# A change to a kernel

A Trainium2 kernel in Tile for eight cores. Each change is traced through the code before it is run; then its result is given, and at the end why.

## The inputs

From the reference program:

~~~python
kernel_name = 'mk_decoder_postln_d1_seqx_r4_d3e54d'
~~~

The reference program's inputs, by name, type and shape, before any split over the cores:

~~~text
x: bfloat16 [8, 256, 512]
ctx_2048: bfloat16 [8, 256, 512]
L0_attn_Wi: bfloat16 [512, 512]
L0_attn_Wf: bfloat16 [512, 512]
L0_attn_Wg: bfloat16 [512, 512]
L0_attn_w_norm: bfloat16 [512]
L0_attn_Wo: bfloat16 [512, 512]
L0_xattn_w: bfloat16 [512]
L0_xattn_u: bfloat16 [512]
L0_ffn_w_gate_up: bfloat16 [2816, 512]
L0_ffn_w_down: bfloat16 [512, 1408]
~~~

## The kernel

This version passes the check below.

~~~python
import concourse.bass as bass
import concourse.tile as tile
from concourse import mybir
BF = mybir.dt.bfloat16
FP16 = mybir.dt.float16
FP = mybir.dt.float32
ALU = mybir.AluOpType
ACT = mybir.ActivationFunctionType
AX = mybir.AxisListType
ALL = ("core_a", "core_b", "hbm")
NEG = -1.0e38
MAGIC = 1536.0
QMAX = 127.0
ORDER = """
spin xTp table0 wf0p xT wf1p wf0 wm0 pf10 wf1 pf00 wm1 wi0p wi1p wm2 wi0 pf01 s3 r3 pf11 wi1 wr1 wr0
wc1 pi00 wr2 wc0 gf0 pv m4 pi01 gf1 wd0 wg0p gi0 wc2 wd1 pm vT wg1p wg0 nw hB0 uw pi10 wd2 hA0 wg1
pi11 hs0 wcon pg00 gi1 pg01 m5a hB1 wo1p gg0 hc m5 wo0p hA1 wo10 xg0 pb pg10 wo01 wo11 sq0 hs1 pg11
wo00 ws0p gg1 va0 po0 s4 tv0 ws0 r4 rv0 xg1 sq1 table1 ws1p xp0 va1 cTp tv1 po1 a0bn rv1 ws1 a0ag
wr3 a0v a0nm a0pw xp1 cT x10 wc3 a1bn wd3 +5 pk0 a1ag kd0 a1v a1nm a1pw +2 ws2p os0 x11 ws2 +3 pk1
bc arrive d0 kd1 oc ea0 aa0 os1 ed0 A0 pB0 ra0 d1 qs0 ps0 ea1 rr0 aa1 ed1 pc qc den0 A1 rvv0 pB1 nu0
ld0 qs1 rd0 ra1 y0 ps1 +27 py0 b0bn rr1 b0ag b0v den1 b0pw b0nm rvv1 ld1 x20 nu1 rd1 am0 table2 y1
sx0 +14 py1 rx0 qx0 er0 qc0_ b1bn pq0 qT0 b1ag +2 G00 b1v b1nm b1pw U00 x21 sl00 G01 uc00 am1 h00
G02 sl01 sx1 rx1 U02 er1 qx1 hm00 sl02 G03 qc1_ h02 pq1 hm02 sl03 U03 qT1 U01 uc03 h03 G11 uc01 U11
h01 hm03 sl11 G10 uc11 hm01 h11 U10 m20 sl10 uh0 sh0 G12 rh0 rq02 rq01 rq00 h10 U12 sl12 cl02 cl01
hm10 ph01 uc12 cl00 G13 hm11 ev01 h12 ph00 sl13 ph02 ev00 U13 ev02 hm12 pd01 h13 hm13 pd00 m21 uh1
sh1 rh1 rq11 pd02 rq12 rq10 cl11 cl12 cl10 ph11 xf0 ph12 ev11 c0bn ev12 +2 pd11 c0ag c0v c0nm c0pw
ph10 o0 ev10 send0 +3 pd10 pd12 xf1 c1s2 c1nm c1t c1v c1pw o1 send1
"""
PLACE = """
spin@PE xTp@PE table0@ACT wf0p@PE xT@DVE wf1p@PE wf0@DVE wm0@DVE pf10@PE wf1@DVE pf00@PE wm1@DVE
wi0p@PE wi1p@PE wm2@DVE wi0@ACT pf01@PE s3@DVE r3@DVE pf11@PE wi1@ACT wr1@DVE wr0@POOL wc1@DVE
pi00@PE wr2@POOL wc0@DVE gf0@ACT pv@PE m4@DVE pi01@PE gf1@ACT wd0@POOL wg0p@PE gi0@ACT wc2@DVE
wd1@POOL pm@PE vT@DVE wg1p@PE wg0@ACT nw@DVE hB0@DVE uw@POOL pi10@PE wd2@POOL hA0@DVE wg1@ACT
pi11@PE hs0@DVE wcon@POOL pg00@PE gi1@ACT pg01@PE m5a@ACT hB1@DVE wo1p@PE gg0@ACT hc@DVE m5@DVE
wo0p@PE hA1@POOL wo10@ACT xg0@DVE pb@PE pg10@PE wo01@DVE wo11@ACT sq0@POOL hs1@DVE pg11@PE wo00@ACT
ws0p@PE gg1@ACT va0@PE po0@PE s4@DVE tv0@DVE ws0@ACT r4@DVE rv0@POOL xg1@DVE sq1@DVE table1@ACT
ws1p@PE xp0@DVE va1@PE cTp@PE tv1@DVE po1@PE a0bn@DVE rv1@POOL ws1@ACT a0ag@DVE wr3@ACT a0v@DVE
a0nm@DVE a0pw@POOL xp1@DVE cT@ACT x10@POOL wc3@DVE a1bn@DVE wd3@POOL pk0@PE a1ag@DVE kd0@ACT a1v@DVE
a1nm@DVE a1pw@POOL ws2p@PE os0@DVE x11@POOL ws2@ACT pk1@PE bc@POOL d0@DVE kd1@ACT oc@DVE ea0@DVE
aa0@ACT os1@DVE ed0@ACT A0@ACT pB0@DVE ra0@ACT d1@POOL qs0@DVE ps0@DVE ea1@ACT rr0@ACT aa1@DVE
ed1@ACT pc@DVE qc@DVE den0@DVE A1@ACT rvv0@DVE pB1@DVE nu0@POOL ld0@ACT qs1@DVE rd0@ACT ra1@ACT
y0@DVE ps1@DVE py0@PE b0bn@DVE rr1@ACT b0ag@DVE b0v@DVE den1@DVE b0pw@POOL b0nm@DVE rvv1@DVE ld1@ACT
x20@DVE nu1@POOL rd1@ACT am0@DVE table2@ACT y1@DVE sx0@DVE py1@PE rx0@DVE qx0@DVE er0@DVE qc0_@DVE
b1bn@DVE pq0@PE qT0@DVE b1ag@DVE G00@PE b1v@DVE b1nm@DVE b1pw@POOL U00@PE x21@DVE sl00@ACT G01@PE
uc00@ACT am1@DVE h00@POOL G02@PE sl01@ACT sx1@DVE rx1@DVE U02@PE er1@DVE qx1@POOL hm00@DVE sl02@ACT
G03@PE qc1_@DVE h02@DVE pq1@PE hm02@DVE sl03@ACT U03@PE qT1@DVE U01@PE uc03@ACT h03@POOL G11@PE
uc01@ACT U11@PE h01@POOL hm03@DVE sl11@ACT G10@PE uc11@ACT hm01@DVE h11@POOL U10@PE m20@DVE sl10@ACT
uh0@DVE sh0@DVE G12@PE rh0@DVE rq02@DVE rq01@ACT rq00@POOL h10@DVE U12@PE sl12@ACT cl02@POOL
cl01@DVE hm10@DVE ph01@PE uc12@ACT cl00@DVE G13@PE hm11@DVE ev01@ACT h12@POOL ph00@PE sl13@ACT
ph02@PE ev00@DVE U13@PE ev02@ACT hm12@DVE pd01@PE h13@DVE hm13@DVE pd00@PE m21@DVE uh1@DVE sh1@DVE
rh1@DVE rq11@DVE pd02@PE rq12@POOL rq10@ACT cl11@DVE cl12@DVE cl10@POOL ph11@PE xf0@DVE ph12@PE
ev11@ACT c0bn@DVE ev12@ACT pd11@PE c0ag@DVE c0v@DVE c0nm@DVE c0pw@POOL ph10@PE o0@DVE ev10@ACT
send0@POOL pd10@PE pd12@PE xf1@DVE c1s2@ACT c1nm@DVE c1t@DVE c1v@DVE c1pw@POOL o1@POOL send1@POOL
"""
STATS = {'a0': 'bn', 'a1': 'bn', 'b0': 'bn', 'b1': 'bn', 'c0': 'bn'}
def input_shard_spec():
    return {
        "x": (ALL, None, None),
        "ctx_2048": (ALL, None, None),
        "L0_ffn_w_gate_up": (ALL, None),
        "L0_ffn_w_down": (ALL, None),
    }
def kernel(tc, ins, outs):
    nc = tc.nc
    x, ctx = ins["x"], ins["ctx_2048"]
    wi, wf, wg, wo = (ins["L0_attn_" + n] for n in ("Wi", "Wf", "Wg", "Wo"))
    wn, ww, wu = ins["L0_attn_w_norm"], ins["L0_xattn_w"], ins["L0_xattn_u"]
    w1, w2 = ins["L0_ffn_w_gate_up"], ins["L0_ffn_w_down"]
    out = outs[0]
    V, S, G, T = nc.vector, nc.scalar, nc.gpsimd, nc.tensor
    with (
        tc.sbuf_pool(name="const", bufs=1) as cp,
        tc.psum_pool(name="pmm", bufs=5) as pmm,
        tc.psum_pool(name="ptp", bufs=2) as ptp,
        tc.psum_pool(name="psm", bufs=1) as psm,
        tc.sbuf_pool(name="work", bufs=2) as wp,
    ):
        def rows(w):
            return w.rearrange("(t p) d -> p t d", p=128)
        xt = cp.tile([128, 2, 512], BF, name="xt")
        raw = {n: cp.tile([128, 4, 512], BF, name="raw" + n) for n in "figo"}
        w1r = cp.tile([128, 3, 512], BF, name="w1r")
        w2r = cp.tile([128, 768], BF, name="w2r")
        ct_ = cp.tile([128, 2, 512], BF, name="ct_")
        vec = cp.tile([12, 128], BF, name="vec")
        A, B = nc.sync.dma_start, nc.scalar.dma_start
        def half(nm, w, h):
            return dict(out=raw[nm][:, 2 * h : 2 * h + 2, :], in_=rows(w[h * 256 : (h + 1) * 256, :]))
        A(out=xt[:], in_=rows(x[0]))
        B(**half("f", wf, 0))
        A(**half("f", wf, 1))
        B(out=w1r[:, 0:2, :], in_=rows(w1[0:256, :]))
        A(out=w1r[0:96, 2, :], in_=w1[256:352, :])
        B(**half("i", wi, 0))
        A(**half("i", wi, 1))
        B(**half("g", wg, 0))
        A(**half("g", wg, 1))
        for k, w in enumerate((wn, ww, wu)):
            A(out=vec[4 * k : 4 * k + 4, :], in_=w[:].rearrange("(t p) -> t p", p=128))
        A(out=w2r[0:64, :], in_=w2[:, 0:768])
        A(out=w2r[64:128, 0:640], in_=w2[:, 768:1408])
        A(out=raw["o"][:], in_=rows(wo[:, :]))
        A(out=ct_[:], in_=rows(ctx[0]))
        ops = {}
        class Op:
            pass
        ENGINE = dict(e.split("@") for e in PLACE.split())
        def op(name, eng, ns, deps, fn, take=None, free=(), at=0, two=1):
            o = Op()
            o.alts = dict(zip(eng.split("/"), ns if isinstance(ns, tuple) else (ns,)))
            o.eng = ENGINE.get(name, eng.split("/")[0])
            o.name, o.fn, o.take, o.free, o.at, o.two = name, fn, take, free, at, two
            o.deps = [d for d in deps if d]
            ops[name] = o
        t_ = {}
        def W2(name, tag, shape, dt):
            t_[name] = wp.tile(shape, dt, tag=tag, name=tag)
            return t_[name]
        def psum(pool, name, shape, dt):
            p = dict(mm=pmm, tp=ptp, sm=psm)[pool]
            t_[name] = p.tile(shape, dt, tag=name if pool == "sm" else pool, name=name)
            return t_[name]
        smt = psm.tile([128, 512], FP, name="smt")
        spun, va, pb = smt[:, 0:256], [smt[:, 256:257], smt[:, 272:273]], smt[:, 288:289]
        pv, pm = smt[:, 304:316], smt[0:1, 384:512]
        def evac(name, dst, src):
            (V.tensor_copy if ops[name].eng == "DVE" else S.copy)(dst, src)
        def affine(name, dst, src, scale, bias):
            e = ops[name].eng
            if e == "ACT":
                S.activation(dst, src, ACT.Copy, bias=bias, scale=scale)
            else:
                (V if e == "DVE" else G).tensor_scalar(dst, src, scale, bias, ALU.mult, ALU.add)
        def pair(name, dst, a, b, f):
            (V if ops[name].eng == "DVE" else G).tensor_tensor(dst, a, b, f)
        def clip(name, a):
            e = V if ops[name].eng == "DVE" else G
            e.tensor_scalar(a, a, MAGIC + QMAX, MAGIC - QMAX, ALU.min, ALU.max)
        def flat(a):
            return a.rearrange("p a b -> p (a b)")
        def tpose(dst_psum, src, idt):
            p = src.shape[0]
            T.transpose(dst_psum, src, idt[0:p, 0:p])
        def absmax(dst, src):
            V.tensor_reduce(dst, src, AX.X, ALU.max, apply_absolute_value=True)
        def ident(dt, name):
            i = cp.tile([128, 128], dt, name=name)
            G.memset(i[:], 1.0)
            G.affine_select(
                out=i[:], in_=i[:], compare_op=ALU.is_equal, fill=0.0,
                base=0, pattern=[[-1, 128]], channel_multiplier=1,
            )
            return i
        def const(shape, dt, name, value, eng=None):
            t = cp.tile(shape, dt, name=name)
            (eng or V).memset(t[:], value)
            return t
        warm = const([128, 256], BF, "warm", 0.0)
        idb = ident(BF, "idb")
        idh = ident(FP16, "idh")
        ones = const([128, 1], BF, "ones", 1.0)
        onesh = const([128, 1], FP16, "onesh", 1.0)
        one1 = const([1, 1], BF, "one1", 1.0)
        mhalf = const([128, 1], FP, "mhalf", -0.5)
        c40 = const([128, 1], FP, "c40", 40.0)
        m3 = const([128, 3], FP, "m3", 1.0)
        V.memset(w2r[64:128, 640:768], 0.0)
        s3, r3 = (cp.tile([128, 3], FP, name=n) for n in ("s3", "r3"))
        s4, r4 = (cp.tile([128, 1], FP, name=n) for n in ("s4", "r4"))
        wh = cp.tile([128, 3, 512], FP16, name="wh")
        wh2 = cp.tile([128, 768], FP16, name="wh2")
        m4 = cp.tile([128, 1], BF, name="m4")
        m5a = cp.tile([1, 128], BF, name="m5a")
        m5 = cp.tile([1, 2, 64], BF, name="m5")
        xT = cp.tile([128, 4, 256], BF, name="xT")
        cT = cp.tile([128, 4, 256], BF, name="cT")
        vT = cp.tile([128, 12], FP, name="vT")
        nw = cp.tile([128, 4], FP, name="nw")
        uw = cp.tile([128, 4], FP, name="uw")
        WT = {nm: cp.tile([128, 4, 512], BF, name="wT" + nm) for nm in "fig"}
        WT["o"] = cp.tile([128, 4, 512], FP16, name="wTo")
        wsend = cp.tile([128, 2112], BF, name="wsend")
        wrecv = cp.tile([128, 8, 2112], BF, name="wrecv")
        orecv = [cp.tile([128, 8, 512], BF, name=f"orecv{c}") for c in range(2)]
        W = 130
        def scan_tiles(nm, dt0, dt1, dto):
            d0 = [None] * 2
            d1 = [None] * 2
            o = [None] * 2
            for c in range(2):
                d0[c] = cp.tile([128, 4, W], dt0, name=f"{nm}d0{c}") if dt0 else None
                d1[c] = cp.tile([128, 4, W], dt1, name=f"{nm}d1{c}")
                o[c] = cp.tile([128, 4 * W + 4], dto, name=f"{nm}o{c}")
                if dt0:
                    G.memset(d0[c][:, :, 0:2], 0.0)
                G.memset(d1[c][:, :, 0:2], NEG if nm == "o" else 0.0)
            return d0, d1, o
        hA, hB, hO = scan_tiles("h", FP, FP, FP16)
        _, oB, oO = scan_tiles("o", None, FP, FP)
        pA, pB, pO = scan_tiles("p", FP, BF, BF)
        _, qB, qO = scan_tiles("q", None, BF, BF)
        wcon = cp.tile([128, 4, W], FP, name="wcon")
        G.memset(wcon[:, :, 0:1], NEG)
        G.memset(wcon[:, :, 1:2], 0.0)
        def cur(o):
            return o[:, 1 : 1 + 4 * W].rearrange("p (a b) -> p a b", a=4)[:, :, 2:W]
        def prev(o):
            return o[:, 2 : 2 + 4 * W].rearrange("p (a b) -> p a b", a=4)[:, :, 0:128]
        def last(o):
            return o[:, 1 : 1 + 4 * W].rearrange("p (a b) -> p a b", a=4)[:, :, W - 1 : W]
        def scan(o, a, b, init, op0, op1):
            V.tensor_tensor_scan(o[:, 1 : 1 + 4 * W], flat(a[:]), flat(b[:]), init, op0, op1)
        def data(t):
            return t[:, :, 2:W]
        def turn(name, dep, at, src, dst, eng, ns, cold):
            def tp():
                p = psum("tp", name + "p", [128, 4, 256], BF)
                for c in range(2):
                    for k in range(4):
                        tpose(p[:, k, c * 128 : (c + 1) * 128], src[:, c, k * 128 : (k + 1) * 128], idb)
            op(name + "p", "PE", 856 if cold else 530, dep, tp, take="tp", at=at)
            op(name, eng, ns, [name + "p"],
               lambda: evac(name, dst[:], t_[name + "p"][:]), free=(name + "p",))
        op("spin", "PE", 2135, [], lambda: spin(10), at=0)
        turn("xT", ["spin"], 2650, xt, xT, "DVE", 598, True)
        turn("cT", [], 11600, ct_, cT, "ACT/DVE", (904, 598), False)
        def spin(n, after=None):
            if after:
                a = t_[after][:]
                a = a[:, 0, 0:1] if len(a.shape) == 3 else a[:, 0:1]
                w = {FP: mhalf, BF: ones, FP16: onesh}[a.dtype]
                T.matmul(smt[0:1, 352:353], w[:], a, start=True, stop=True)
            for _ in range(int(n)):
                T.matmul(spun, warm[:, 0:128], warm[:], start=True, stop=True)
        def wtrans(nm, h, at, eng):
            key = f"w{nm}{h}"
            def tp():
                p = psum("tp", key + "p", [128, 4, 256], BF)
                for e in range(2):
                    for k in range(4):
                        tpose(
                            p[:, k, e * 128 : (e + 1) * 128],
                            raw[nm][:, 2 * h + e, k * 128 : (k + 1) * 128], idb,
                        )
            op(key + "p", "PE", 856 if key == "wf0" else 640 if key == "wf1" else 530, [], tp, take="tp", at=at)
            op(key, eng, (904, 598) if eng[0] == "A" else (598, 904), [key + "p"],
               lambda: evac(key, WT[nm][:, :, h * 256 : (h + 1) * 256], t_[key + "p"][:]),
               free=(key + "p",))
        for nm, h, at, eng in (
            ("f", 0, 3400, "ACT/DVE"), ("f", 1, 4200, "ACT/DVE"), ("i", 0, 6150, "ACT/DVE"),
            ("i", 1, 6900, "DVE/ACT"), ("g", 0, 7750, "DVE/ACT"), ("g", 1, 8550, "ACT/DVE"),
        ):
            wtrans(nm, h, at, eng)
        def vecs():
            T.matmul(pv, vec[:], idb[0:12, 0:12], start=True, stop=True)
        op("pv", "PE", 115, [], vecs, at=8800)
        op("vT", "DVE", 77, ["pv"], lambda: V.tensor_copy(vT[:], pv))
        op("nw", "DVE", 70, ["vT"], lambda: V.tensor_scalar(nw[:], vT[:, 0:4], -1.0, None, ALU.mult))
        def wcons():
            for k in range(4):
                G.tensor_copy(wcon[:, k, 2:W], vT[:, 4 + k : 5 + k].to_broadcast([128, 128]))
        def uws():
            G.tensor_tensor(uw[:], vT[:, 4:8], vT[:, 8:12], ALU.add)
            G.tensor_scalar(uw[:], uw[:], -1.0, 40.0, ALU.mult, ALU.add)
        op("wcon", "POOL", 920, ["vT"], wcons)
        op("uw", "POOL", 407, ["vT"], uws)
        def wo_tp(h):
            p = psum("tp", f"wo{h}p", [128, 2, 512], BF)
            for kk in range(2):
                for e in range(4):
                    k = 2 * h + kk
                    tpose(
                        p[:, kk, e * 128 : (e + 1) * 128],
                        raw["o"][:, e, k * 128 : (k + 1) * 128], idb,
                    )
        def wo_ev(name, h, kk):
            k = 2 * h + kk
            src, dst = t_[f"wo{h}p"][:, kk, :], WT["o"][:, k, :]
            if ops[name].eng == "DVE":
                V.tensor_scalar(dst, src, nw[:, k : k + 1], None, ALU.mult)
            else:
                S.activation(dst, src, ACT.Copy, scale=nw[:, k : k + 1])
        for h in range(2):
            op(f"wo{h}p", "PE", 530, [], lambda h=h: wo_tp(h), take="tp", at=10750)
            for kk, eng in enumerate(("DVE/ACT", "ACT/DVE")):
                op(f"wo{h}{kk}", eng, (571, 392) if kk else (392, 571), [f"wo{h}p", "nw"],
                   lambda h=h, kk=kk: wo_ev(f"wo{h}{kk}", h, kk), free=(f"wo{h}p",))
        row3 = (128, 128, 96)
        def w1_int(t):
            r = row3[t]
            affine(f"wr{t}", wh[0:r, t, :], w1r[0:r, t, :], r3[0:r, t : t + 1], MAGIC)
        def deq(name, dst, src, s):
            (V if ops[name].eng == "DVE" else G).tensor_scalar(dst, src, -MAGIC, s, ALU.add, ALU.mult)
        def w1_deq(t):
            r = row3[t]
            deq(f"wd{t}", w1r[0:r, t, :], wh[0:r, t, :], s3[0:r, t : t + 1])
        for t in range(3):
            op(f"wm{t}", "DVE", 602, [], lambda t=t: absmax(m3[0 : row3[t], t : t + 1], w1r[0 : row3[t], t, :]),
               at=(5050, 5050, 5350)[t])
            op(f"wr{t}", "ACT/DVE/POOL", (613, 263, 640), ["r3"], lambda t=t: w1_int(t))
            op(f"wc{t}", "DVE/POOL", (202, 1880), [f"wr{t}"], lambda t=t: clip(f"wc{t}", wh[0 : row3[t], t, :]))
            op(f"wd{t}", "POOL/DVE", (640, 263), [f"wc{t}"], lambda t=t: w1_deq(t))
        op("s3", "DVE", 70, ["wm0", "wm1", "wm2"],
           lambda: V.tensor_scalar(s3[:], m3[:], 1.0 / QMAX, 1e-8, ALU.mult, ALU.max))
        op("r3", "DVE", 88, ["s3"], lambda: V.reciprocal(r3[:], s3[:]))
        def w1_tp(h):
            p = psum("tp", f"ws{h}p", [128, 2, 352], BF)
            for kk in range(2):
                k = 2 * h + kk
                for rt in range(3):
                    tpose(
                        p[:, kk, rt * 128 : rt * 128 + row3[rt]],
                        w1r[0 : row3[rt], rt, k * 128 : (k + 1) * 128], idb,
                    )
        for h in range(2):
            op(f"ws{h}p", "PE", 330, ["wd0", "wd1", "wd2"], lambda h=h: w1_tp(h), take="tp")
            op(f"ws{h}", "ACT/DVE", (638, 436), [f"ws{h}p"],
               lambda h=h: evac(f"ws{h}", wsend[:, h * 704 : (h + 1) * 704], flat(t_[f"ws{h}p"][:])),
               free=(f"ws{h}p",))
        def w2_pm():
            T.matmul(pm, m4[:], idb[:], start=True, stop=True)
        def w2_m5():
            V.tensor_tensor(
                m5[:], m5a[:, 0:64].unsqueeze(1).to_broadcast([1, 2, 64]),
                m5a[:, 64:128].unsqueeze(1).to_broadcast([1, 2, 64]), ALU.max,
            )
        def w2_pb():
            T.matmul(pb, flat(m5[:]), one1[:], start=True, stop=True)
        def w2_tp():
            p = psum("tp", "ws2p", [128, 6, 128], BF)
            for j in range(6):
                tpose(p[:, j, :], w2r[:, j * 128 : (j + 1) * 128], idb)
        op("m4", "DVE", 869, [], lambda: absmax(m4[:], w2r[:]), at=9150)
        op("pm", "PE", 150, ["m4"], w2_pm)
        op("m5a", "ACT", 158, ["pm"], lambda: S.copy(m5a[:], pm))
        op("m5", "DVE", 135, ["m5a"], w2_m5)
        op("pb", "PE", 100, ["m5"], w2_pb)
        op("s4", "DVE", 65, ["pb"],
           lambda: V.tensor_scalar(s4[:], pb, 1.0 / QMAX, 1e-8, ALU.mult, ALU.max))
        op("r4", "DVE", 75, ["s4"], lambda: V.reciprocal(r4[:], s4[:]))
        op("wr3", "ACT/DVE/POOL", (827, 329, 900), ["r4"],
           lambda: affine("wr3", wh2[:], w2r[:], r4[:], MAGIC))
        op("wc3", "DVE/POOL", (269, 2600), ["wr3"], lambda: clip("wc3", wh2[:]))
        op("wd3", "POOL/DVE", (900, 329), ["wc3"], lambda: deq("wd3", w2r[:], wh2[:], s4[:]))
        op("ws2p", "PE", 330, ["wd3"], w2_tp, take="tp")
        op("ws2", "ACT/DVE", (638, 436), ["ws2p"],
           lambda: evac("ws2", wsend[:, 1408:2112], flat(t_["ws2p"][:])[:, 0:704]), free=("ws2p",))
        def bcast():
            cc.remote_dma_broadcast_einops(
                wrecv[:], wsend[:], remote_sem=cc.sems[0], repeat="R p f -> S p R f"
            )
            cc.wait_inc(cc.sems[0], 16, acquire=[wrecv[:]])
        op("bc", "POOL", 10, ["ws0", "ws1", "ws2"], bcast)
        def ln_ops(pre, src, dep, dst, name, eng, free=(), summed=True):
            g = lambda n: t_[pre + n][:]
            small = ("s2", "nm", "t", "v", "rs", "nb")
            made = {}
            def target():
                return made.setdefault(0, dst()) if not made else made[0]
            def junk():
                return flat(t_["sq" + pre[1]][:]) if pre[0] == "a" else target()
            def sq():
                for n in small:
                    W2(pre + n, "l" + n, [128, 1], FP)
                S.activation(junk(), src(), ACT.Square, accum_out=g("s2"))
            def total():
                W2(pre + "s1", "ls1", [128, 1], FP)
                S.activation(junk(), src(), ACT.Copy, accum_out=g("s1"))
            def bn():
                for n in small:
                    W2(pre + n, "l" + n, [128, 1], FP)
                V.bn_stats(W2(pre + "st", "lst", [128, 6], FP)[:], src())
            if STATS.get(pre) == "bn":
                op(pre + "bn", "DVE", 602, dep, bn)
                op(pre + "ag", "DVE", 75, [pre + "bn"],
                   lambda: V.bn_aggr(W2(pre + "mv", "lmv", [128, 2], FP)[:], g("st")))
                op(pre + "v", "DVE", 69, [pre + "ag"],
                   lambda: V.tensor_scalar(g("v"), g("mv")[:, 1:2], 1e-5, None, ALU.add))
                op(pre + "nm", "DVE", 69, [pre + "ag"],
                   lambda: V.tensor_scalar(g("nm"), g("mv")[:, 0:1], -1.0, None, ALU.mult))
            else:
                if not summed:
                    op(pre + "s1", "ACT", 613, dep, total)
                    dep = [pre + "s1"]
                op(pre + "s2", "ACT", 613, dep, sq)
                op(pre + "nm", "DVE", 69, dep + [pre + "s2"],
                   lambda: V.tensor_scalar(g("nm"), g("s1"), -1.0 / 512, None, ALU.mult))
                op(pre + "t", "DVE", 69, [pre + "s2"],
                   lambda: V.tensor_scalar(g("t"), g("s2"), 1.0 / 512, 1e-5, ALU.mult, ALU.add))
                op(pre + "v", "DVE", 130, [pre + "t", pre + "nm"],
                   lambda: V.scalar_tensor_tensor(g("v"), g("nm"), g("nm"), g("t"), ALU.mult,
                                                  ALU.subtract, reverse1=True))
            op(pre + "pw", "POOL", 505, [pre + "v"],
               lambda: G.tensor_tensor(g("rs"), g("v"), mhalf[:], ALU.pow))
            def apply():
                if ops[name].eng != "ACT":
                    e = V if ops[name].eng == "DVE" else G
                    e.tensor_scalar(target(), src(), g("nm"), g("rs"), ALU.add, ALU.mult)
                else:
                    S.activation(target(), src(), ACT.Identity, bias=g("nb"), scale=g("rs"))
            to_act = ENGINE.get(name, eng) == "ACT"
            if to_act:
                op(pre + "nb", "DVE", 70, [pre + "pw"],
                   lambda: V.tensor_tensor(g("nb"), g("nm"), g("rs"), ALU.mult))
            op(name, "DVE/ACT" if free else "DVE/ACT/POOL", (720, 664) if free else (456, 706, 660),
               [pre + "nm"] + [pre + "nb" if to_act else pre + "pw"], apply, free=free)
            if name not in ENGINE:
                ops[name].eng = eng
        def proj(c, nm, h):
            key = f"p{nm}{c}"
            if h == 0:
                psum("mm", key + "0", [128, 4, 128], FP)
            for e in (2 * h, 2 * h + 1):
                for k in range(4):
                    T.matmul(
                        t_[key + "0"][:, e, :], WT[nm][:, k, e * 128 : (e + 1) * 128],
                        xT[:, k, c * 128 : (c + 1) * 128],
                        start=(k == 0), stop=(k == 3),
                    )
        def gate(c, nm):
            src = t_[f"p{nm}{c}0"][:]
            if nm == "f":
                S.activation(data(hA[c]), src, ACT.Tanh, scale=0.5)
            elif nm == "i":
                S.activation(data(hB[c]), src, ACT.Silu)
            else:
                S.activation(W2(f"sg{c}", "sg", [128, 4, 128], FP16)[:], src, ACT.Silu)
        def hgrn(c):
            for nm in "fig":
                for h in range(2):
                    op(f"p{nm}{c}{h}", "PE", 530, ["xT", f"w{nm}{h}", f"p{nm}{c}0" if h else None],
                       lambda nm=nm, h=h: proj(c, nm, h), take=None if h else "mm")
                op(f"g{nm}{c}", "ACT", 478, [f"p{nm}{c}1", "table0"], lambda nm=nm: gate(c, nm),
                   free=(f"p{nm}{c}0",))
            op(f"hB{c}", "DVE", 602, [f"gf{c}", f"gi{c}"],
               lambda: V.scalar_tensor_tensor(
                   data(hB[c]), data(hA[c]), 1.0, data(hB[c]), ALU.subtract, ALU.mult))
            op(f"hA{c}", "DVE/POOL/ACT", (335, 577, 520), [f"hB{c}"],
               lambda: affine(f"hA{c}", data(hA[c]), data(hA[c]), 0.5, 0.5))
            if c:
                op("hc", "DVE", 71, ["hs0"], lambda: V.tensor_copy(hB[1][:, :, 1:2], last(hO[0])))
            op(f"hs{c}", "DVE", 1132, [f"hA{c}", f"hB{c}", "hc" if c else None],
               lambda: scan(hO[c], hA[c], hB[c], 0.0, ALU.mult, ALU.add))
            def xg():
                pair(f"xg{c}", W2(f"xg{c}", "xg", [128, 4, 128], FP16)[:], cur(hO[c]), t_[f"sg{c}"][:], ALU.mult)
            op(f"xg{c}", "DVE/POOL", (335, 1110), [f"hs{c}", f"gg{c}"], xg)
            def sq():
                d, a = W2(f"sq{c}", "sq", [128, 4, 128], BF)[:], t_[f"xg{c}"][:]
                if ops[f"sq{c}"].eng == "ACT":
                    S.square(d, a)
                else:
                    pair(f"sq{c}", d, a, a, ALU.mult)
            op(f"sq{c}", "ACT/DVE/POOL", (520, 335, 1110), [f"xg{c}"], sq)
            def po():
                p = psum("mm", f"po{c}", [128, 512], FP)
                for e in range(4):
                    T.matmul(p[:], t_[f"xg{c}"][:, e, :], WT["o"][:, e, :], start=(e == 0), stop=(e == 3))
            def pvar():
                for e in range(4):
                    T.matmul(va[c], t_[f"sq{c}"][:, e, :], ones[:], start=(e == 0), stop=(e == 3))
            def tv():
                V.tensor_scalar(W2(f"tv{c}", "tv", [128, 1], FP)[:], va[c], 1.0 / 512, 4e-5, ALU.mult, ALU.add)
            def rv():
                G.tensor_tensor(W2(f"rv{c}", "rv", [128, 1], FP)[:], t_[f"tv{c}"][:], mhalf[:], ALU.pow)
            def xp():
                V.scalar_tensor_tensor(
                    W2(f"xp{c}", "xp", [128, 512], FP)[:], t_[f"po{c}"][:], t_[f"rv{c}"][:], xt[:, c, :],
                    ALU.mult, ALU.add, accum_out=W2(f"a{c}s1", "ls1", [128, 1], FP)[:])
            op(f"po{c}", "PE", 1060, [f"xg{c}"] + [f"wo{h}{k}" for h in range(2) for k in range(2)], po, take="mm")
            op(f"va{c}", "PE", 80, [f"sq{c}"], pvar)
            op(f"tv{c}", "DVE", 65, [f"va{c}"], tv)
            op(f"rv{c}", "POOL", 505, [f"tv{c}"], rv)
            op(f"xp{c}", "DVE", 663, [f"po{c}", f"rv{c}"], xp, free=(f"po{c}",))
            def dst():
                return W2(f"x1{c}", "x1", [128, 512], FP16)[:]
            ln_ops(f"a{c}", lambda: t_[f"xp{c}"][:], [f"xp{c}"], dst, f"x1{c}", "DVE")
        def wkv(c):
            F4 = [128, 4, 128]
            def pk():
                p = psum("tp", f"pk{c}", F4, FP16)
                for k in range(4):
                    tpose(p[:, k, :], t_[f"x1{c}"][:, k * 128 : (k + 1) * 128], idh)
            op(f"pk{c}", "PE", 260, [f"x1{c}"], pk, take="tp")
            op(f"kd{c}", "ACT/DVE", (478, 598), [f"pk{c}"], lambda: evac(f"kd{c}", data(oB[c]), t_[f"pk{c}"][:]), free=(f"pk{c}",))
            if c:
                for n, b, o in (("o", oB, oO), ("q", qB, qO), ("p", pB, pO)):
                    op(n + "c", "DVE", 71, [n + "s0"], lambda b=b, o=o: V.tensor_copy(b[1][:, :, 1:2], last(o[0])))
            op(f"os{c}", "DVE", 1132, [f"kd{c}", "wcon", "oc" if c else None],
               lambda: scan(oO[c], oB[c], wcon, NEG, ALU.max, ALU.add))
            op(f"d{c}", "DVE/POOL", (602, 1110), [f"os{c}"],
               lambda: pair(f"d{c}", W2(f"d{c}", "d", F4, FP)[:], data(oB[c]), prev(oO[c]), ALU.subtract))
            def ea():
                e = W2(f"ea{c}", "ea", F4, FP)[:]
                if ops[f"ea{c}"].eng == "DVE":
                    V.tensor_scalar(e, t_[f"d{c}"][:], 0.0, None, ALU.min)
                else:
                    S.activation(e, t_[f"d{c}"][:], ACT.Relu, scale=-1.0)
            def aa():
                a = W2(f"aa{c}", "aa", F4, FP)[:]
                if ops[f"aa{c}"].eng == "DVE":
                    V.tensor_scalar(a, t_[f"d{c}"][:], 0.0, None, ALU.max)
                else:
                    S.activation(a, t_[f"d{c}"][:], ACT.Relu)
            op(f"ea{c}", "DVE/ACT", (335, 520), [f"d{c}"], ea)
            op(f"aa{c}", "ACT/DVE", (520, 335), [f"d{c}"], aa)
            def ra():
                r = W2(f"ra{c}", "ra", F4, FP)
                for k in range(4):
                    S.activation(r[:, k, :], t_[f"d{c}"][:, k, :], ACT.Relu, bias=uw[:, k : k + 1], scale=-1.0)
            op(f"ra{c}", "ACT", 1626, [f"d{c}", "uw"], ra)
            op(f"ed{c}", "ACT", 520, [f"ea{c}", "table1"],
               lambda: S.activation(data(qB[c]), t_[f"ea{c}"][:], ACT.Exp,
                                    scale=1.0 if ops[f"ea{c}"].eng == "DVE" else -1.0))
            op(f"A{c}", "ACT", 520, [f"aa{c}", "table1"],
               lambda: S.activation(data(pA[c]), t_[f"aa{c}"][:], ACT.Exp, scale=-1.0))
            op(f"rr{c}", "ACT", 613, [f"ra{c}", "table1"],
               lambda: S.activation(W2(f"rr{c}", "rr", F4, BF)[:], t_[f"ra{c}"][:], ACT.Exp, bias=c40[:], scale=-1.0))
            vv = cT[:, :, c * 128 : (c + 1) * 128]
            op(f"pB{c}", "DVE/POOL", (335, 1110), [f"ed{c}", "cT"],
               lambda: pair(f"pB{c}", data(pB[c]), data(qB[c]), vv, ALU.mult))
            op(f"qs{c}", "DVE", 1132, [f"A{c}", f"ed{c}", "qc" if c else None],
               lambda: scan(qO[c], pA[c], qB[c], 0.0, ALU.mult, ALU.add))
            op(f"ps{c}", "DVE", 1132, [f"A{c}", f"pB{c}", "pc" if c else None],
               lambda: scan(pO[c], pA[c], pB[c], 0.0, ALU.mult, ALU.add))
            op(f"den{c}", "DVE/POOL", (335, 1110), [f"qs{c}", f"rr{c}"],
               lambda: pair(f"den{c}", W2(f"den{c}", "den", F4, BF)[:], prev(qO[c]), t_[f"rr{c}"][:], ALU.add))
            op(f"ld{c}", "ACT", 520, [f"den{c}", "table1"],
               lambda: S.activation(t_[f"ra{c}"][:], t_[f"den{c}"][:], ACT.Ln))
            op(f"rd{c}", "ACT", 520, [f"ld{c}", "table1"],
               lambda: S.activation(t_[f"den{c}"][:], t_[f"ra{c}"][:], ACT.Exp, scale=-1.0))
            op(f"rvv{c}", "POOL/DVE", (1110, 335), [f"rr{c}", "cT"],
               lambda: pair(f"rvv{c}", W2(f"nu{c}", "nu", F4, BF)[:], t_[f"rr{c}"][:], vv, ALU.mult))
            op(f"nu{c}", "DVE/POOL", (335, 1110), [f"ps{c}", f"rvv{c}"],
               lambda: pair(f"nu{c}", t_[f"nu{c}"][:], prev(pO[c]), t_[f"nu{c}"][:], ALU.add))
            op(f"y{c}", "DVE/POOL", (335, 1110), [f"nu{c}", f"rd{c}"],
               lambda: pair(f"y{c}", t_[f"nu{c}"][:], t_[f"nu{c}"][:], t_[f"den{c}"][:], ALU.mult))
            def py():
                p = psum("mm", f"py{c}", [128, 512], FP)
                T.matmul(p[:], idh[:], t_[f"x1{c}"][:], start=True, stop=False)
                for k in range(4):
                    T.matmul(
                        p[:, k * 128 : (k + 1) * 128], t_[f"nu{c}"][:, k, :], idb[:],
                        start=False, stop=(k == 3),
                    )
            op(f"py{c}", "PE", 600, [f"y{c}"], py, take="mm")
            def dst():
                return W2(f"x2{c}", "x2", [128, 512], FP)[:]
            ln_ops(f"b{c}", lambda: t_[f"py{c}"][:], [f"py{c}"], dst, f"x2{c}", "ACT",
                   free=(f"py{c}",), summed=False)
        def w2col(k):
            return 1408 + 128 * (k % 6) + 64 * (k // 6)
        PARTS = ((0, 4), (4, 8), (8, 11))
        def ffn(c):
            g = lambda n: t_[n + str(c)]
            def am():
                for n in ("m", "sx", "rx", "er", "m2", "uh", "rh", "sh"):
                    W2(n + str(c), n, [128, 1], FP)
                W2(f"hm{c}", "hm", [128, 4], FP)
                absmax(g("m")[:], g("x2")[:])
            op(f"am{c}", "DVE", 602, [f"x2{c}"], am)
            op(f"sx{c}", "DVE", 69, [f"am{c}"],
               lambda: V.tensor_scalar(g("sx")[:], g("m")[:], 1.0 / QMAX, 1e-8, ALU.mult, ALU.max))
            op(f"rx{c}", "DVE", 75, [f"sx{c}"], lambda: V.reciprocal(g("rx")[:], g("sx")[:]))
            op(f"er{c}", "DVE", 69, [f"rx{c}"],
               lambda: V.tensor_scalar(g("er")[:], g("rx")[:], 1e-8, None, ALU.mult))
            op(f"qx{c}", "ACT/DVE/POOL", (613, 396, 660), [f"rx{c}"],
               lambda: affine(f"qx{c}", W2(f"qx{c}", "qx", [128, 512], FP16)[:], g("x2")[:], g("rx")[:], MAGIC))
            op(f"qc{c}_", "DVE/POOL", (202, 1880), [f"qx{c}"], lambda: clip(f"qc{c}_", g("qx")[:]))
            def pq():
                p = psum("tp", f"pq{c}", [128, 4, 128], FP16)
                for k in range(4):
                    tpose(p[:, k, :], g("qx")[:, k * 128 : (k + 1) * 128], idh)
            op(f"pq{c}", "PE", 260, [f"qc{c}_"], pq, take="tp")
            def unbias(name, dst, src):
                if ops[name].eng == "DVE":
                    V.tensor_scalar(dst, src, -MAGIC, None, ALU.add)
                else:
                    S.activation(dst, src, ACT.Copy, bias=-MAGIC)
            op(f"qT{c}", "DVE/ACT", (331, 478), [f"pq{c}"],
               lambda: unbias(f"qT{c}", W2(f"qT{c}", "sq", [128, 4, 128], BF)[:], g("pq")[:]),
               free=(f"pq{c}",))
            def up(j, nm, r):
                if nm == "G":
                    psum("mm", f"U{c}{j}", [128, 352], FP)
                    psum("mm", f"G{c}{j}", [128, 352], FP)
                p = t_[f"{nm}{c}{j}"]
                for k in range(4):
                    T.matmul(
                        p[:], g("qT")[:, k, :], wrecv[:, r, k * 352 : (k + 1) * 352],
                        start=(k == 0), stop=(k == 3),
                    )
            def sl(j):
                S.activation(W2(f"sl{c}{j}", "sl", [128, 352], FP)[:], t_[f"G{c}{j}"][:], ACT.Silu, scale=g("sx")[:])
            def hh(j):
                if f"h{c}" not in t_:
                    W2(f"h{c}", "h", [128, 1408], FP)
                u = t_[("uc" if by_pool(j) else "U") + f"{c}{j}"]
                pair(f"h{c}{j}", g("h")[:, j * 352 : (j + 1) * 352], t_[f"sl{c}{j}"][:], u[:], ALU.mult)
            def by_pool(j):
                return ENGINE.get(f"h{c}{j}") == "POOL"
            def uc(j):
                S.copy(W2(f"uc{c}{j}", "uc", [128, 352], FP)[:], t_[f"U{c}{j}"][:])
            for j in range(4):
                op(f"G{c}{j}", "PE", 700, [f"qT{c}", "arrive"], lambda j=j: up(j, "G", j), take="mm", two=2)
                op(f"U{c}{j}", "PE", 700, [f"qT{c}", "arrive", f"G{c}{j}"], lambda j=j: up(j, "U", 4 + j))
                op(f"sl{c}{j}", "ACT", 438, [f"G{c}{j}", "table2"], lambda j=j: sl(j), take="sl", free=(f"G{c}{j}",))
                if by_pool(j):
                    op(f"uc{c}{j}", "ACT", 344, [f"U{c}{j}"], lambda j=j: uc(j), take="uc", free=(f"U{c}{j}",))
                op(f"h{c}{j}", "DVE/POOL", (435, 790), [f"sl{c}{j}", (f"uc{c}{j}" if by_pool(j) else f"U{c}{j}")],
                   lambda j=j: hh(j), free=(f"uc{c}{j}" if by_pool(j) else f"U{c}{j}", f"sl{c}{j}"))
                op(f"hm{c}{j}", "DVE", 435, [f"h{c}{j}"],
                   lambda j=j: absmax(g("hm")[:, j : j + 1], g("h")[:, j * 352 : (j + 1) * 352]))
            op(f"m2{c}", "DVE", 73, [f"hm{c}{j}" for j in range(4)],
               lambda: V.tensor_reduce(g("m2")[:], g("hm")[:], AX.X, ALU.max))
            op(f"uh{c}", "DVE", 130, [f"m2{c}", f"er{c}"],
               lambda: V.tensor_scalar(g("uh")[:], g("m2")[:], 1.0 / QMAX, g("er")[:], ALU.mult, ALU.max))
            op(f"rh{c}", "DVE", 75, [f"uh{c}"], lambda: V.reciprocal(g("rh")[:], g("uh")[:]))
            op(f"sh{c}", "DVE", 130, [f"uh{c}"],
               lambda: V.tensor_scalar(g("sh")[:], g("uh")[:], g("sx")[:], None, ALU.mult))
            def rounded(n):
                lo, hi = PARTS[n]
                q = W2(f"qh{c}{n}", f"qh{n}", [128, (hi - lo) * 128], FP16)[:]
                src = g("h")[:, lo * 128 : hi * 128]
                affine(f"rq{c}{n}", q, src, g("rh")[:], MAGIC)
            def ph(n):
                lo, hi = PARTS[n]
                p = psum("tp", f"ph{c}{n}", [128, hi - lo, 128], FP16)
                for k in range(hi - lo):
                    tpose(p[:, k, :], t_[f"qh{c}{n}"][:, k * 128 : (k + 1) * 128], idh)
            def ev(n):
                lo, hi = PARTS[n]
                d = W2(f"hT{c}{n}", f"hT{n}", [128, hi - lo, 128], BF)[:]
                unbias(f"ev{c}{n}", d, t_[f"ph{c}{n}"][:])
            def pd(n):
                lo, hi = PARTS[n]
                if n == 1:
                    psum("mm", f"pd{c}1", [128, 512], FP)
                for k in range(lo, hi):
                    T.matmul(
                        t_[f"pd{c}1"][:].rearrange("p (r o) -> p r o", r=8), t_[f"hT{c}{n}"][:, k - lo, :],
                        wrecv[:, :, w2col(k) : w2col(k) + 64],
                        start=(k == 4), stop=(k == 10),
                    )
            for n in range(3):
                k = (512, 512, 384)[n]
                op(f"rq{c}{n}", "ACT/DVE/POOL", (186 + k * 5 // 6, 130 + k * 25 // 48, 130 + k * 52 // 50), [f"rh{c}"], lambda n=n: rounded(n))
                op(f"cl{c}{n}", "DVE/POOL", (69 + k * 25 // 96, 100 + k * 7 // 2), [f"rq{c}{n}"],
                   lambda n=n: clip(f"cl{c}{n}", t_[f"qh{c}{n}"][:]))
                op(f"ph{c}{n}", "PE", 260, [f"cl{c}{n}"], lambda n=n: ph(n), take="tp")
                op(f"ev{c}{n}", "DVE/ACT", (64 + k * 25 // 48, 51 + k * 5 // 6), [f"ph{c}{n}"],
                   lambda n=n: ev(n), free=(f"ph{c}{n}",))
            op(f"pd{c}1", "PE", 1060, [f"ev{c}1", "arrive"], lambda: pd(1), take="mm")
            op(f"pd{c}0", "PE", 1060, [f"ev{c}0", f"pd{c}1"], lambda: pd(0))
            op(f"pd{c}2", "PE", 790, [f"ev{c}2", f"pd{c}0"], lambda: pd(2))
            op(f"xf{c}", "DVE", 663, [f"pd{c}2", f"sh{c}"],
               lambda: V.scalar_tensor_tensor(
                   W2(f"xf{c}", "xp", [128, 512], FP)[:], t_[f"pd{c}1"][:], g("sh")[:], g("x2")[:],
                   ALU.mult, ALU.add, accum_out=W2(f"c{c}s1", "ls1", [128, 1], FP)[:]), free=(f"pd{c}1",))
            def dst():
                return W2(f"o{c}", "o", [128, 512], BF)[:]
            ln_ops(f"c{c}", lambda: t_[f"xf{c}"][:], [f"xf{c}"], dst, f"o{c}", "DVE")
            def gather():
                cc.remote_dma_broadcast_einops(
                    orecv[c][:], t_[f"o{c}"][:], remote_sem=cc.sems[1 + c], repeat="R p f -> S p R f"
                )
                cc.wait_inc(cc.sems[1 + c], 16, acquire=[orecv[c][:]])
                nc.sync.dma_start(
                    out=out[:, c * 128 : (c + 1) * 128, :].rearrange("b p d -> p b d"),
                    in_=orecv[c][:],
                )
            op(f"send{c}", "POOL", 10, [f"o{c}"], gather)
        op("table0", "ACT", 1283, [], lambda: S.preload_act_table_set("silu_and_others"), at=2892)
        hgrn(0)
        hgrn(1)
        op("table1", "ACT", 1283, [f"g{n}{c}" for n in "fig" for c in range(2)],
           lambda: S.preload_act_table_set("natural_log_exp_and_others"))
        wkv(0)
        wkv(1)
        op("table2", "ACT", 1283, ["rd0", "rd1"], lambda: S.preload_act_table_set("silu_and_others"))
        op("arrive", "ARR", 13400, ["bc"], lambda: None)
        ffn(0)
        ffn(1)
        order = ORDER.split()
        with tc.collective(
            replica_groups=[list(range(8))],
            shared_outs=[wrecv[:], orecv[0][:], orecv[1][:]], sems=3,
        ) as cc:
            with tc.manual_schedule(engines={
                mybir.EngineType.PE, mybir.EngineType.Activation, mybir.EngineType.DVE,
                mybir.EngineType.Pool,
            }):
                for n in order:
                    if n[0] == "+":
                        spin(*n[1:].split("@"))
                    else:
                        ops[n].fn()
~~~

## The check

Each version is built for the chip and then run in the instruction-level simulator with its race detector on. The run must end, and the outputs must be finite and agree with the reference within bounds. A version can fail by a data race, a semaphore race, a deadlock, NaN or inf, wrong values, a read of memory that it has not written, or a refusal by the build. The simulator fills memory that was never written with NaN and refuses most reads of bytes that still belong to an earlier tile. Tile gives a tile its slot at its first write; tiles of one tag take their slots in the order in which the code first writes them, while other ready work may be reordered; a deadlock over slots is found when the kernel is built.

## Change 1, to the kernel above

~~~diff
--- before.py
+++ after.py
@@ -1,6 +1,7 @@
 import concourse.bass as bass
 import concourse.tile as tile
 from concourse import mybir
+from concourse.libnrt import PhysicalAddress, get_dma_mask_from_physical, logical_to_physical_core_id
 BF = mybir.dt.bfloat16
 FP16 = mybir.dt.float16
 FP = mybir.dt.float32
@@ -660,14 +661,22 @@
                 return W2(f"o{c}", "o", [128, 512], BF)[:]
             ln_ops(f"c{c}", lambda: t_[f"xf{c}"][:], [f"xf{c}"], dst, f"o{c}", "DVE")
             def gather():
-                cc.remote_dma_broadcast_einops(
-                    orecv[c][:], t_[f"o{c}"][:], remote_sem=cc.sems[1 + c], repeat="R p f -> S p R f"
-                )
-                cc.wait_inc(cc.sems[1 + c], 16, acquire=[orecv[c][:]])
-                nc.sync.dma_start(
-                    out=out[:, c * 128 : (c + 1) * 128, :].rearrange("b p d -> p b d"),
-                    in_=orecv[c][:],
-                )
+                sem = cc.sems[1 + c]
+                for arm in tc.SwitchCoreId([mybir.EngineType.Pool, mybir.EngineType.SP]):
+                    rank = arm.logical % 8
+                    phys = [logical_to_physical_core_id(arm.logical - rank + r, arm.node_id_4) for r in range(8)]
+                    to = PhysicalAddress.from_phys(phys[0])
+                    masks = [get_dma_mask_from_physical(p, phys[0]) for p in phys]
+                    cc.remote_dma(
+                        orecv[c][:, rank, :], t_[f"o{c}"][:], remote_sem=sem,
+                        pid=to.pnc, routing_id=to.rid, dma_engine_mask=masks[rank],
+                    )
+                    if rank == 0:
+                        cc.wait_inc(sem, sum(m.bit_count() for m in masks), acquire=[orecv[c][:]])
+                        nc.sync.dma_start(
+                            out=out[:, c * 128 : (c + 1) * 128, :].rearrange("b p d -> p b d"),
+                            in_=orecv[c][:],
+                        )
             op(f"send{c}", "POOL", 10, [f"o{c}"], gather)
         op("table0", "ACT", 1283, [], lambda: S.preload_act_table_set("silu_and_others"), at=2892)
         hgrn(0)
~~~

### Trace

1. The hunks.
   - Hunk 1 imports `PhysicalAddress`, `get_dma_mask_from_physical` and `logical_to_physical_core_id`. It touches no memory.
   - Hunk 2 rewrites `gather()`, the body of `send0` and `send1`. The broadcast of `o{c}` into every core's `orecv[c]` becomes one `cc.remote_dma` per core, aimed at the core of rank 0. The constant 16 in the wait becomes a sum of bit counts. The wait and the store to `out` move under `if rank == 0`. Buffers touched: `o0`, `o1`, `orecv[0]`, `orecv[1]` and `out`. Semaphores: `cc.sems[1]` and `cc.sems[2]`. No PSUM bank, pool tag or tile shape changes.

2. Names and shapes. `logical_to_physical_core_id`, `PhysicalAddress.from_phys` and `get_dma_mask_from_physical` are imported before use; their bodies are not printed. The destination `orecv[c][:, rank, :]` comes from `cp.tile([128, 8, 512], BF)`, so it is [128, 512] in BF. The source `t_[f"o{c}"][:]` is `W2(f"o{c}", "o", [128, 512], BF)`, the same shape and dtype. Partitions step in dim 0 on both sides, as the Trainium skill on SBUF asks, and a row offset of `rank` × 1024 bytes stays inside the 8192-byte row. Shapes close.

3. The arms by hand.
   - `arm.logical` = 0: `rank` 0, base 0, `phys` lists logical cores 0 to 7, and the target is `phys[0]`.
   - `arm.logical` = 3: `rank` 3, `arm.logical - rank + r` is again 0 to 7, and `masks[3]` belongs to the pair (3, 0). The write goes to slice 3.
   - `arm.logical` = 7: slice 7.
   - A second group, such as `arm.logical` = 11: `rank` 3, base 8. It sends to core 8, so groups do not mix.

   The slices 0 to 7 are disjoint and cover `orecv[c]` on rank 0. Slot order agrees with the old `"R p f -> S p R f"`, where R indexes the sender. Rank 0 also sends to itself, since `remote_dma` stands outside the `if`, so slice 0 is written too.

4. Does the semaphore count match? Before, rank 0 received 8 pieces and waited for 16, which is 2 per sender. Now it waits for `sum(m.bit_count() for m in masks)`, and each sender passes `masks[rank]` as `dma_engine_mask`. The Trainium skill on DMA says that each participating engine's last descriptor posts a +1 only after that engine's data. If a remote DMA posts one per engine in its mask, the total arriving is exactly the sum, for any mask width. Sender and waiter compute the masks from the same `phys` list, because the base removes the rank. How `remote_dma` counts is not printed; the printed arithmetic is at least self-consistent.

5. Can another increment meet that wait? `sems=3` gives index 0 to `bcast`, 1 to `send0` and 2 to `send1`. Each of the last two is used once per core, and the wait asks for the full total, so a partial set from several senders cannot satisfy it. On ranks 1 to 7 nothing targets `sems[1]` or `sems[2]`, and no wait on them is executed there. The removed broadcast and the removed waits go together on those ranks. No semaphore race is visible.

6. Could rank 0 wait for ever? Its Pool stops in `send0` until all eight `o0` pieces land. Ranks 1 to 7 send without waiting, and their `o0` depends on local work and on the `wrecv` broadcast. That broadcast is issued by `bc`, far earlier in every core's `ORDER`. Rank 0's later Pool work, `c1pw` and `o1`, waits behind `send0` only on that core, as it did when the wait was 16. Nothing that a peer does before its `send0` needs rank 0's later work. There is no cycle.

7. Source lifetime. Tag `o` lies in `work` with `bufs=2`, and it has two tiles, `o0` and `o1`. No third tile of that tag is written, so an in-flight send cannot lose its source to a successor.

8. Destination lifetime. `orecv[c]` is a `const` tile with its own name, listed in `shared_outs`, and no local engine writes it. On rank 0 the reader is the sync DMA to `out`, after `cc.wait_inc(..., acquire=[orecv[c][:]])`. Engine lists match use: Pool issues the send and the wait, SP issues the store, and `SwitchCoreId` names exactly those two. The dependence between Pool's acquire and SP's store stays inside one arm, and Tile makes its semaphores. How the switch behaves inside `manual_schedule` is not shown.

9. Hardware hazards. The Trainium skill warns of crossbar transposes beside remote writes. Transposes here are `T.transpose` on PE, and no DMA carries `transpose=True`, so that hazard has no partner. Traffic into rank 0 falls to one piece per sender, still into SBUF.

10. Who writes `out` now? On rank 0, both halves are stored: `c` = 0 covers rows 0 to 127 and `c` = 1 rows 128 to 255, for all eight batches. On ranks 1 to 7 no line writes `out` at all. If the check reads every core's copy, seven are never written, and NaN follows at once. If it takes one copy of a result that every core held identically, rank 0's is complete. The file declares `input_shard_spec` and no output spec, so the result is one full tensor. Which core's copy is read is not in the printed lines, so this question stays open and is the main risk.

11. Numerics on rank 0: the same BF tiles land in the same slices and are stored by the same rearranged DMA. No value changes.

12. Weighing. Slices, masks, wait totals, lifetimes and cross-core waiting all agree on the printed lines. The riskiest new access is rank 0's store from `orecv[c]`, closed by the `wait_inc` on the summed masks with its `acquire`. What remains is the unwritten `out` on ranks 1 to 7, which would show as NaN if those copies are compared, and behind it a refusal of the switch by the builder. A single gathered tensor taken from the first core is somewhat likelier, so a pass is forecast with little margin.

Verdict before the run: it passes the check (chance of passing: 57 in 100).

### Result

The version passed the check.

## Why change 1 passed

A near version read memory that it had not written, or went out of bounds:

~~~text
concourse.bass_interp.WorkerFailure: Worker process crashed during simulation: 2 (exit code 1), 3 (exit code 1), 4 (exit code 1), 5 (exit code 1), 6 (exit code 1), 7 (exit code 1), 8 (exit code 1)
Worker 2 raised RuntimeError: Attempt to read data for sbuf tensor orecv0_176 (id: 44) accessed memory that's uninitialized
(The other workers' errors are in this exception's `raised`, and on stderr.)
~~~

From that version to this one:

~~~diff
--- before.py
+++ after.py
@@ -663,5 +663,5 @@
             def gather():
                 sem = cc.sems[1 + c]
-                for arm in tc.SwitchCoreId([mybir.EngineType.Pool]):
+                for arm in tc.SwitchCoreId([mybir.EngineType.Pool, mybir.EngineType.SP]):
                     rank = arm.logical % 8
                     phys = [logical_to_physical_core_id(arm.logical - rank + r, arm.node_id_4) for r in range(8)]
@@ -674,8 +674,8 @@
                     if rank == 0:
                         cc.wait_inc(sem, sum(m.bit_count() for m in masks), acquire=[orecv[c][:]])
-                nc.sync.dma_start(
-                    out=out[:, c * 128 : (c + 1) * 128, :].rearrange("b p d -> p b d"),
-                    in_=orecv[c][:],
-                )
+                        nc.sync.dma_start(
+                            out=out[:, c * 128 : (c + 1) * 128, :].rearrange("b p d -> p b d"),
+                            in_=orecv[c][:],
+                        )
             op(f"send{c}", "POOL", 10, [f"o{c}"], gather)
         op("table0", "ACT", 1283, [], lambda: S.preload_act_table_set("silu_and_others"), at=2892)
~~~

The riskiest place is the store from `orecv[c]`. Each core now sends one slice to rank 0 only, so on ranks 1 to 7 nothing writes `orecv[0]` or `orecv[1]`. The store stands under `if rank == 0:`, so only the core whose eight slices are filled reads them.

The near version kept `nc.sync.dma_start` after the loop, with a switch over Pool alone. Every core then ran the store. Its run shows seven workers, 2 to 8, crashing; worker 2 read `orecv0_176`, "uninitialized". These are likely ranks 1 to 7, with the workers numbered from 1.

By the tools' rules, `wait_inc` by default executes nothing itself: it makes this core's later reads and writes of the acquired buffer wait. A reader after the join waits for the largest total, and the join pads the other arms up to it. So on those cores the padded count let the store through, but no data had come. That padding follows from the rule; the message does not show it.

On rank 0 the in-arm store waits for the sum of `m.bit_count()` over the masks the senders use, and each sender passes `masks[rank]` from the same `phys` list. Naming `mybir.EngineType.SP` matches the engine that now issues the store inside the arm.

On a chip. No chip run of this version is shown, and a pass in the simulator leaves that open.

The trace in hindsight. Steps 8 and 10 reached the deciding placement, but step 10 left open which core's copy of `out` is read. Step 6 is false: "Its Pool stops in `send0` until all eight `o0` pieces land", and `c1pw` and `o1` wait behind it "as it did when the wait was 16". By default `wait_inc` holds no engine; later accesses of `orecv[c]` wait, before and after the change. The no-cycle conclusion survives. Step 8 repeats the error in "Pool issues the send and the wait": Pool issues the send alone, and the store carries the wait. Step 5's "no wait on them is executed there" is false as well: the join pads the counts on ranks 1 to 7 up to rank 0's total, and the end of the kernel waits for every announced count. Its finding of no semaphore race stands. Step 9 is false: "Traffic into rank 0 falls to one piece per sender". It was already one per sender, eight for each half; in these sends the traffic into ranks 1 to 7 falls to none.

The pass settles step 10's doubt about the unwritten `out` copies, and step 12's about a builder refusal. Step 4 on `remote_dma` counting and step 8 on the switch under `manual_schedule` rested on unprinted code.

To carry over. When a broadcast becomes a send to one core, check that every read of the receive buffer sits in the arm of the core that receives. A declared count, padded at the join, does not mean that data arrived on the others.
